# A change to a kernel

A Trainium2 kernel in raw Bass. Each change is traced through the code before it is run; then its result is given, and at the end why.

## The inputs

From the reference program:

~~~python
kernel_name = 'mk_perceiver_d1_seqx_r4_85c551'
~~~

The reference program's inputs, by name, type and shape:

~~~text
x: float32 [64, 32, 256]
ctx_1024: float32 [64, 257, 256]
L0_xattn_Wq: float32 [256, 256]
L0_xattn_bq: float32 [256]
L0_xattn_Wk: float32 [256, 256]
L0_xattn_bk: float32 [256]
L0_xattn_Wv: float32 [256, 256]
L0_xattn_bv: float32 [256]
L0_attn_Wq: float32 [256, 256]
L0_attn_bq: float32 [256]
L0_attn_Wk: float32 [256, 256]
L0_attn_bk: float32 [256]
L0_attn_Wv: float32 [256, 256]
L0_attn_bv: float32 [256]
L0_attn_Wo: float32 [256, 256]
L0_attn_bo: float32 [256]
L0_ffn_gate_W: float32 [256, 8]
L0_ffn_W1: float32 [8, 256, 512]
L0_ffn_b1: float32 [8, 512]
L0_ffn_W2: float32 [8, 512, 256]
L0_ffn_b2: float32 [8, 256]
~~~

## The kernel

This version passes the check below. Parts that the changes do not touch are left out, as marked.

~~~python
from contextlib import ExitStack
import numpy as np
import concourse.bass as bass
from concourse import mybir
ALU = mybir.AluOpType
ACT = mybir.ActivationFunctionType
AX = mybir.AxisListType
F32 = mybir.dt.float32
BF16 = mybir.dt.bfloat16
I32 = mybir.dt.int32
U32 = mybir.dt.uint32
P = 128
B, T, D = 64, 32, 256
S = 257
H, DH = 16, 16
E, HID = 8, 512
N = B * T
GB = P // T
G = N // P
DC = D // P
SK = (S - 1) // P
HC = P // DH
HQ = P // T
TOP = 2
TILES = (N * TOP - E) // P + E
LOOK = 8
RING = 4
TABLE = -(-TILES // LOOK) * LOOK
SLOTS = E * N + TABLE * P
ROPE_BASE = 10000.0
LN_EPS = 1e-5
MASKED = -1e30
C_IDENT = 0
C_ROPE = C_IDENT + P
C_HEAD = C_ROPE + T
C_VHEAD = C_HEAD + HC
C_CAUSAL = C_VHEAD + HQ
C_EXPERT = C_CAUSAL + T
C_FIRST = C_EXPERT + E
C_TOKEN = C_FIRST + E
C_TILE = C_TOKEN + 1
C_FULL = C_TILE + TABLE
C_EARLIER = C_FULL + N // P
C_UP_TO = C_EARLIER + P
C_END = C_UP_TO + E * E
def shape_constants():
# ... lines 47 to 54 left out
    c[:, C_CAUSAL:C_CAUSAL + T] = np.where(np.arange(T)[None, :] > (p % T)[:, None], MASKED, 0.0)
    c[:, C_EXPERT:C_EXPERT + E] = np.arange(E)
    c[:, C_FIRST:C_FIRST + E] = np.arange(E) * N
    c[:, C_TOKEN] = p
    c[:, C_TILE:C_TILE + TABLE] = np.arange(TABLE)
    c[:, C_FULL:C_FULL + N // P] = np.arange(N // P) * P
    c[:, C_EARLIER:C_EARLIER + P] = p[:, None] < p[None, :]
    c[:, C_UP_TO:C_END] = np.tri(E).reshape(1, E * E)
    return c
def empty_slots():
    slots = np.zeros((SLOTS, 2), np.int32)
    slots[:, 0] = N + np.arange(SLOTS) % P
    return slots
class Group:
    def __init__(self, i, c):
        self.i, self.c, self.p = i, c, c % 2
    def count(self, before=0):
        return self.i * 2 + (self.c + 1 - before)
    def visits(self):
        return self.i + (self.c // 2 + 1)
    def index(self):
        return self.i * 2 + self.c
class Tile:
    def __init__(self, i, c):
        self.i, self.c, self.pair, self.ring, self.slot = i, c, c % 2, c % RING, c % LOOK
    def index(self):
        return self.i * LOOK + self.c
    def count(self, before=0):
        return self.i * LOOK + (self.c + 1 - before)
    def ring_visits(self):
        return self.i * (LOOK // RING) + (self.c // RING + 1)
    def slot_visits(self):
        return self.i + (self.c // LOOK + 1)
    def ahead(self, n):
        return Tile(self.i, self.c + n)
def tiles(engine, step):
    whole = (TILES - RING) // LOOK
    for c in range(LOOK):
        t = Tile(0, c)
        step(t, *(t.ahead(k) for k in (1, 2, RING)))
    with engine.Fori(1, whole) as i:
        for c in range(LOOK):
            t = Tile(i, c)
            step(t, *(t.ahead(k) for k in (1, 2, RING)))
    for n in range(whole * LOOK, TILES):
        t = Tile(n // LOOK, n % LOOK)
        step(t, *(t.ahead(k) if n + k < TILES else None for k in (1, 2, RING)))
def wait(engine, semaphore, value):
    if not (isinstance(value, int) and value <= 0):
        engine.wait_ge(semaphore, value)
def pipeline(engine, slot):
    def groups(i, u, known):
        return [Group(i, u - lag) if not known or 0 <= 2 * i + u - lag < G else None for lag in (0, 1, 2, 3, -1)]
    for t in range(4):
        slot(*groups(t // 2, t % 2, True))
    with engine.Fori(2, G // 2 - 1) as i:
        for u in range(2):
            slot(*groups(i, u, False))
    for t in range(G - 2, G + 3):
        slot(*groups(t // 2, t % 2, True))
def run(*steps):
    for step, group in steps:
        if group is not None:
            step(group)
def wait_apart(engine, semaphore, value, passed):
    wait(engine, semaphore, value)
    if not isinstance(value, int):
        engine.sem_inc(passed, 1)
def perceiver_layer(nc, x, ctx, consts, slots_init, xWq, xbq, xWk, xbk, xWvT, xbv, WqT, bq, WkT, bk, WvT, bv, WoT, bo,
                    gate_W, W1, b1, W2, b2, out):
    SCALE = float(D) ** -0.5
    ATT_SCALE = float(DH) ** -0.5
    with ExitStack() as stack:
        slots = nc.dram_tensor("slots", (SLOTS, 2), I32, kind="Internal").ap()
        normed_rows = nc.dram_tensor("normed_rows", (N + P, D), F32, kind="Internal").ap()
        def sb(name, shape, dt=F32):
            return stack.enter_context(nc.sbuf_tensor(name, shape, dt))
        def ps(name, shape=(P, 512), dt=F32):
            return stack.enter_context(nc.psum_tensor(name, list(shape), dt))
        def sem(name):
            return stack.enter_context(nc.semaphore(name))
        cst = sb("cst", [P, C_END])
# ... lines 137 to 186 left out
        k_heads = sb("k_heads", [P, DC, GB, HC * T])
# ... lines 188 to 195 left out
        yT = sb("yT", [P, DC, P])
        x2 = sb("x2", [P, 2, D])
        xn3 = sb("xn3", [P, 2, D])
        x3 = sb("x3", [P, 2, D])
        xn3T = sb("xn3T", [P, DC, P])
        gate_w = sb("gate_w", [P, DC, E])
        logitsT = sb("logitsT", [E, P])
# ... lines 203 to 216 left out
        own_place = sb("own_place", [P, TOP, E])
        place = sb("place", [P, TOP])
        place_slot = sb("place_slot", [P, TOP], I32)
        token = sb("token", [P, 2])
        slot_row = sb("slot_row", [P, TOP, 2], I32)
        counts = sb("counts", [1, E])
        started = sb("started", [1, E, N // P])
        tile_count = sb("tile_count", [1, E])
        up_to = sb("up_to", [1, E, E])
        tile_end = sb("tile_end", [1, E])
        row_skip = sb("row_skip", [1, E])
        passed = sb("passed", [1, TABLE, E])
        passed_rows = sb("passed_rows", [1, TABLE, E])
        tile_expert = sb("tile_expert", [1, 2, TABLE])
        tile_row = sb("tile_row", [1, 2, TABLE])
        table = sb("table", [1, 2, TABLE], I32)
        w1 = sb("w1", [P, E, DC, HID])
        w2 = sb("w2", [P, E, HID // P, D])
        b1_cols = sb("b1_cols", [P, E, HID // P])
        w1_now = sb("w1_now", [P, 2, DC, HID])
        b2_rows = sb("b2_rows", [P, E, D])
        ids = sb("ids", [P, LOOK, 2], I32)
        reused = ctxT[:].rearrange("p g b c s -> p (g b c s)")
        widths = (RING * D, 2 * D, 2 * D, 2 * HID, 2 * HID)
        xg, xgT, exp_out, hid, hid_relu = (reused[:, sum(widths[:n]):sum(widths[:n + 1])] for n in range(len(widths)))
# ... lines 242 to 244 left out
        hid = hid.rearrange("p (t c n) -> p t c n", t=2, c=HID // P)
        hid_relu = hid_relu.rearrange("p (t c n) -> p t c n", t=2, c=HID // P)
        exp_scaled = sb("exp_scaled", [P, 2, D])
        turn = [ps("turn0"), ps("turn1")]
        xa = [ps("xa0"), ps("xa1")]
        sa = [ps("sa0"), ps("sa1"), ps("sa2")]
        gp = ps("gp")
        exp_bank = [sa[2], gp]
        consts_in, xw_in, xb_in, sw_in, rows_in = (sem(n) for n in ("consts_in", "xw_in", "xb_in", "sw_in", "rows_in"))
        x_loaded = [sem("x_loaded0"), sem("x_loaded1")]
        ctx_loaded = [sem("ctx_loaded0"), sem("ctx_loaded1")]
        out_stored = [sem("out_stored0"), sem("out_stored1")]
        ones_set, power_set, fused, fused_copied, fused_bias, bias_copied = (
            sem(n) for n in ("ones_set", "power_set", "fused", "fused_copied", "fused_bias", "bias_copied"))
        names = ("stats1 mv1 eps1 rstd1 xn1 xn1T_ps xn1T_ready x_bv_ready qbk0 qbk_ready qkT_ps qkT_ready "
# ... lines 260 to 265 left out
                 "xn3T_ps xn3T_ready logitsT_ps logitsT_ready logits_ps logit_bias_ready gate_exp_ready "
                 "gate_recip gates_ready top_gates_ready top_index top_expert_ready chosen_ready routed_ready "
                 "routed_sum rank_ps places_ready place_ready place_slot_ready top_sum_ready top_recip row_ready token_ready "
                 "counts_ps counts_ready started_ready tile_count_ready up_to_ready tile_end_ready row_skip_ready passed_ready "
                 "passed_rows_ready tile_sums table_ready "
                 "xgT_ps xgT_ready w1_ready hid_ps hid_biased hid_ready exp_ps exp_out_ready exp_scaled_ready")
        rows_stored = [sem("rows_stored0"), sem("rows_stored1")]
        slots_empty, spare_set, spare_stored, gate_in, w1_in, w2_in, exp_b_in, tri_ready = (
            sem(n) for n in ("slots_empty", "spare_set", "spare_stored", "gate_in", "w1_in", "w2_in", "exp_b_in", "tri_ready"))
        scattered = sem("scattered")
        ids_loaded = [sem(f"ids_loaded{n}") for n in range(LOOK)]
        gathered = [sem(f"gathered{n}") for n in range(RING)]
        added = sem("added")
        dve_passed, pool_passed, pe_passed = sem("dve_passed"), sem("pool_passed"), sem("pe_passed")
        s = {n: sem(n) for n in names.split()}
        block = stack.enter_context(nc.Block())
        def as_heads(ap, h, w):
            return ap.rearrange("p (h w) -> p h w", h=h, w=w)
        @block.sync
        def _(sp):
            sp.dma_start(raw_wq[:], xWq.rearrange("(c p) d -> p c d", p=P)).then_inc(xw_in, 16)
            sp.dma_start(raw_wk[:], xWk.rearrange("(c p) d -> p c d", p=P)).then_inc(xw_in, 16)
            def load_x(g):
                sp.dma_start(x_in[:, g.p], x[bass.ds(g.index() * P, P)]).then_inc(x_loaded[g.p], 16)
            def load_context(g):
                src = ctx[bass.ds(g.index() * GB, GB)]
# ... lines 292 to 313 left out
            sp.dma_start(gate_w[:], gate_W.rearrange("(c p) e -> p c e", p=P)).then_inc(gate_in, 16)
            sp.dma_start(slots.rearrange("(a b) c -> a (b c)", a=P), slots_init.rearrange("(a b) c -> a (b c)", a=P)).then_inc(slots_empty, 16)
            load(Group(0, 1))
            with nc.allow_non_contiguous_dma(reason="bias columns"):
                for m in range(HID // P):
                    sp.dma_start(b1_cols[:, :, m], b1[:, m * P:(m + 1) * P].rearrange("e p -> p e")).then_inc(exp_b_in, 16)
            sp.wait_ge(spare_set, 1)
            sp.dma_start(out[N:N + P], exp_scaled[:, 0]).then_inc(spare_stored, 16)
            sp.dma_start(normed_rows[N:N + P], exp_scaled[:, 0]).then_inc(spare_stored, 16)
            def store(d):
                sp.wait_ge(s["xn3_ready"], d.count())
                sp.dma_start(normed_rows[bass.ds(d.index() * P, P)], xn3[:, d.p]).then_inc(rows_stored[d.p], 16)
                sp.wait_ge(s["x3_ready"], d.count())
                sp.dma_start(out[bass.ds(d.index() * P, P)], x3[:, d.p]).then_inc(out_stored[d.p], 16)
            def load_expert(a):
                src, w, weights_in = (W1, w1, w1_in) if a.p == 0 else (W2, w2, w2_in)
                e = bass.ds(a.i + a.c // 2, 1)
                sp.dma_start(w[:, e].rearrange("p e c n -> p (e c) n"), src[e].rearrange("e (c p) n -> p (e c) n", p=P)).then_inc(weights_in, 16)
                if a.p == 1:
                    sp.dma_start(b2_rows[:, e].rearrange("p e n -> p (e n)"), b2[e].broadcast_to([P, D])).then_inc(exp_b_in, 16)
# ... lines 334 to 340 left out
            def first_slot(t):
                return sp.value_load(table[0:1, 1, bass.ds(t.index(), 1)], min_val=0, max_val=SLOTS - P)
            def load_ids(t, first):
                sp.dma_start(ids[:, t.slot], slots[bass.ds(first, P)]).then_inc(ids_loaded[t.slot], 16)
# ... lines 345 to 349 left out
            with sp.Fori(0, (TABLE - LOOK) // LOOK) as i:
                for c in range(LOOK):
                    t = Tile(i, c)
                    sp.wait_ge(added, t.count() * 16)
                    load_ids(t.ahead(LOOK), first_slot(t.ahead(LOOK)))
            for n in range(TILES, TABLE):
                sp.wait_ge(ids_loaded[n % LOOK], 16 * (TABLE // LOOK))
            sp.wait_ge(added, 16 * TILES)
        @block.gpsimd
        def _(pool):
            nc.gpsimd.memset(ones[:], 1.0).then_inc(ones_set, 1)
            nc.gpsimd.memset(eps[:], LN_EPS)
            nc.gpsimd.memset(power[:], -0.5).then_inc(power_set, 1)
            pool.wait_ge(power_set, 1)
            nc.gpsimd.memset(exp_scaled[:, 0], 0.0).then_inc(spare_set, 1)
# ... lines 365 to 367 left out
            def rstd_of(g, n):
                pool.wait_ge(s[f"mv{n}"], g.count())
                nc.gpsimd.tensor_tensor(var_eps[:, n - 1], mean_var[:, n - 1, 1:2], eps[:], ALU.add).then_inc(s[f"eps{n}"], 1)
                pool.wait_ge(s[f"eps{n}"], g.count())
                nc.gpsimd.tensor_tensor(rstd[:, n - 1], var_eps[:, n - 1], power[:], ALU.pow).then_inc(s[f"rstd{n}"], 1)
            def residual1(g):
                pool.wait_ge(x_loaded[g.p], g.visits() * 16)
                nc.gpsimd.tensor_tensor(x_bv[:, g.p], x_in[:, g.p], xbv_rows[:], ALU.add).then_inc(s["x_bv_ready"], 1)
# ... lines 376 to 384 left out
            def less_largest(b):
                pool.wait_ge(s["att_max_ready"], b.count())
                nc.gpsimd.tensor_tensor(att_sub[:], att[:], att_max[:].unsqueeze(2).broadcast_to([P, H, T]),
                                        ALU.subtract).then_inc(s["att_sub_ready"], 1)
            def residual2(a):
                pool.wait_ge(s["x1_ready"], a.count())
                nc.gpsimd.tensor_tensor(x1_bo[:, a.p], x1[:, a.p], bo_rows[:], ALU.add).then_inc(s["x1_bo_ready"], 1)
            def residual3(d):
                pool.wait_ge(s["xn3_ready"], d.count())
                if not (isinstance(d.i, int) and d.index() < 2):
                    pool.wait_ge(out_stored[d.p], d.visits() * 16 - 16)
                nc.gpsimd.tensor_tensor(x3[:, d.p], x2[:, d.p], xn3[:, d.p], ALU.add).then_inc(s["x3_ready"], 1)
            def scatter(c):
                if isinstance(c.i, int) and c.index() == 0:
                    pool.wait_ge(slots_empty, 16)
                pool.wait_ge(s["row_ready"], c.count())
                wait_apart(pool, s["place_slot_ready"], c.count(), pool_passed)
                for k in range(TOP):
                    nc.gpsimd.indirect_dma_start(
                        out=slots, out_offset=bass.IndirectOffsetOnAxis(ap=place_slot[:, k:k + 1], axis=0),
                        in_=slot_row[:, k], in_offset=None).then_inc(scattered, 16)
            def slot(a, b, d, c, f):
                run((key_heads, b), (lambda g: rstd_of(g, 1), f), (lambda g: rstd_of(g, 3), d), (less_largest, b), (residual3, d),
                    (residual1, f), (lambda g: rstd_of(g, 2), a), (residual2, a), (scatter, c))
            pipeline(pool, slot)
            for sm in rows_stored + out_stored:
                pool.wait_ge(sm, 16 * (G // 2))
            pool.wait_ge(spare_stored, 32)
            def gather(t):
                wait_apart(pool, ids_loaded[t.slot], t.slot_visits() * 16, pool_passed)
                nc.gpsimd.indirect_dma_start(
                    out=xg[:, t.ring], out_offset=None, in_=normed_rows,
                    in_offset=bass.IndirectOffsetOnAxis(ap=ids[:, t.slot, 0:1], axis=0)).then_inc(gathered[t.ring], 16)
            for n in range(RING):
                gather(Tile(0, n))
            def step(t, following, after, ahead):
                if ahead is not None:
                    pool.wait_ge(s["xgT_ps"], t.count())
                    gather(ahead)
                pool.wait_ge(s["exp_scaled_ready"], t.count())
                wait_apart(pool, added, t.count(1) * 16, pool_passed)
                nc.gpsimd.indirect_dma_start(
                    out=out, out_offset=bass.IndirectOffsetOnAxis(ap=ids[:, t.slot, 0:1], axis=0),
                    in_=exp_scaled[:, t.pair], in_offset=None, compute_op=ALU.add).then_inc(added, 16)
            tiles(pool, step)
        @block.scalar
        def _(act):
            act.wait_ge(fused, 1)
            nc.scalar.activation(wqk[:], xa[0][:].rearrange("p (c d) -> p c d", c=DC), ACT.Copy, scale=SCALE).then_inc(fused_copied, 1)
            def copy_out(dst, bank, cols, ready, done, g):
                act.wait_ge(s[ready], g.count())
                nc.scalar.copy(dst, bank[:, 0:cols]).then_inc(s[done], 1)
# ... lines 437 to 441 left out
            def turned(g, b):
                act.wait_ge(s["turned"], g.count(1) * 5 + (b + 1))
                nc.scalar.copy(ctxT[:, g.p, b, :, 0:S - 1], turn[b % 2][:].rearrange("p (c k) -> p c k", c=DC)).then_inc(s["ctxT_ready"], 1)
            def turned_last(g):
                act.wait_ge(s["turned"], g.count(1) * 5 + 5)
                nc.scalar.copy(ctxT[:, g.p, :, :, S - 1],
                               turn[0][:, 0:2 * P].rearrange("p (c b t) -> p b c t", c=DC, b=GB)[:, :, :, 0]).then_inc(s["ctxT_ready"], 1)
# ... lines 449 to 451 left out
            def flat(ap):
                return ap[:].rearrange("p c t -> p (c t)")
            def norm1T(a):
                copy_out(flat(xn1T), xa[0], D, "xn1T_ps", "xn1T_ready", a)
            def norm2T(b):
                copy_out(flat(xn2T), sa[0], D, "xn2T_ps", "xn2T_ready", b)
            def norm3T(c):
                copy_out(flat(xn3T), gp, D, "xn3T_ps", "xn3T_ready", c)
            def queries(a):
                if isinstance(a.i, int) and a.index() == 0:
                    act.wait_ge(bias_copied, 3)
                with_bias(qkT, xa[1], bqk, "qkT_ps", "qkT_ready", a)
# ... lines 464 to 478 left out
            def cross_exp(a):
                act.wait_ge(s["ebias_ready"], a.count())
                nc.scalar.activation(probs[:], xa[0][:, 0:S], ACT.Exp, bias=ebias[:],
                                     accum_out=ssum[:, 0:1]).then_inc(s["probs_ready"], 1)
            def cross_probsT(a):
                copy_out(flat(probsT), xa[1], D, "probsT_ps", "probsT_ready", a)
            def cross_mixT(a):
                copy_out(flat(mixT), xa[0], D, "mixT_ps", "mixT_ready", a)
            def gates_exp(c):
                act.wait_ge(s["logit_bias_ready"], c.count())
                nc.scalar.activation(gate_exp[:], gp[:, 3 * P:3 * P + E], ACT.Exp, bias=logit_bias[:],
                                     accum_out=gate_sum[:, 0:1]).then_inc(s["gate_exp_ready"], 1)
            def self_exp(b):
                act.wait_ge(s["att_sub_ready"], b.count())
                nc.scalar.activation(att_exp[:], att_sub[:], ACT.Exp, scale=ATT_SCALE).then_inc(s["att_exp_ready"], 1)
            def self_weightsT(d):
                copy_out(flat(attT), sa[2], 512, "attT_ps", "attT_ready", d)
            def self_yT(d):
                copy_out(flat(yT), sa[2], D, "yT_ps", "yT_ready", d)
# ... lines 498 to 509 left out
            def current_w1(t):
                e = act.value_load(table[0:1, 0, bass.ds(t.index(), 1)], min_val=0, max_val=E - 1)
                wait(act, s["hid_ps"], t.count(2))
                nc.scalar.copy(w1_now[:, t.pair].unsqueeze(1), w1[:, bass.ds(e, 1)]).then_inc(s["w1_ready"], 1)
            def expert_xT(t):
                act.wait_ge(s["xgT_ps"], t.count())
                nc.scalar.copy(xgT[:, t.pair], turn[t.pair][:, 0:D].rearrange("p (c t) -> p c t", c=DC)).then_inc(s["xgT_ready"], 1)
# ... lines 517 to 520 left out
            expert_xT(Tile(0, 0))
            expert_xT(Tile(0, 1))
            tiles(act, step)
        @block.vector
        def _(dve):
            dve.wait_ge(consts_in, 16)
            nc.vector.tensor_copy(v_heads[:, :, :, :, DH].rearrange("p b c h -> p (b c) h"),
                                  vhead_mask.unsqueeze(1).broadcast_to([P, GB * H // HQ, HQ]))
            def norm(g, n, src):
                nc.vector.bn_stats(stats[:, n - 1], src).then_inc(s[f"stats{n}"], 1)
            def mean_of(g, n):
                wait_apart(dve, s[f"stats{n}"], g.count(), dve_passed)
                nc.vector.bn_aggr(mean_var[:, n - 1], stats[:, n - 1]).then_inc(s[f"mv{n}"], 1)
            def normed(g, n, src, dst, done):
                dve.wait_ge(s[f"rstd{n}"], g.count())
                nc.vector.tensor_scalar(dst, src, mean_var[:, n - 1, 0:1], rstd[:, n - 1], ALU.subtract, ALU.mult).then_inc(s[done], 1)
            def norm1(g):
                dve.wait_ge(x_loaded[g.p], g.visits() * 16)
                norm(g, 1, x_in[:, g.p])
            def normed1(g):
                normed(g, 1, x_in[:, g.p], xn1[:, g.p], "xn1")
            def bias_score(g):
                dve.wait_ge(s["xn1"], g.count())
                nc.vector.tensor_tensor_reduce(out=xn1_bk[:], in0=xn1[:, g.p], in1=wqbk_rows[:], scale=1.0, scalar=0.0,
                                               op0=ALU.mult, op1=ALU.add, accum_out=qbk[:, g.p, 0:1]).then_inc(s["qbk0"], 1)
            def bias_score_end(g):
                dve.wait_ge(s["qbk0"], g.count())
                nc.vector.tensor_tensor(qbk[:, g.p, 1:2], qbk[:, g.p, 0:1], bqbk[:], ALU.add).then_inc(s["qbk_ready"], 1)
# ... lines 549 to 565 left out
            def gate_sum_of(c):
                dve.wait_ge(s["gate_exp_ready"], c.count())
                nc.vector.reciprocal(gate_sum[:, 1:2], gate_sum[:, 0:1]).then_inc(s["gate_recip"], 1)
            def gates_of(c):
                dve.wait_ge(s["gate_recip"], c.count())
                nc.vector.tensor_scalar(gates[:], gate_exp[:], gate_sum[:, 1:2], None, ALU.mult).then_inc(s["gates_ready"], 1)
            def largest_gates(c):
                wait_apart(dve, s["gates_ready"], c.count(), dve_passed)
                nc.vector.max(top_gates[:], gates[:]).then_inc(s["top_gates_ready"], 1)
            def largest_experts(c):
                wait_apart(dve, s["top_gates_ready"], c.count(), dve_passed)
                nc.vector.max_index(top_experts[:], top_gates[:], gates[:]).then_inc(s["top_index"], 1)
                nc.vector.tensor_scalar(top_sum[:, 0:1], top_gates[:, 0:1], top_gates[:, 1:2], 1e-8, ALU.add, ALU.add).then_inc(s["top_sum_ready"], 1)
# ... lines 579 to 588 left out
            def routed_rows(c):
                dve.wait_ge(s["chosen_ready"], c.count() * TOP)
                nc.vector.tensor_tensor(routed[:], chosen[:, 0], chosen[:, 1], ALU.add).then_inc(s["routed_ready"], 1)
            def slot_rows(c):
                wait(dve, scattered, c.count(1) * (16 * TOP))
                dve.wait_ge(s["top_recip"], c.count())
                nc.vector.tensor_scalar(slot_row[:, :, 1].bitcast(F32), top_gates[:, 0:TOP], top_sum[:, 1:2], None, ALU.mult)
                nc.vector.tensor_copy(slot_row[:, :, 0], token[:, 0:1].broadcast_to([P, TOP])).then_inc(s["row_ready"], 1)
                dve.wait_ge(s["routed_ready"], c.count())
                nc.vector.tensor_tensor(routed_before[:, 1 - c.p], routed_before[:, c.p], routed[:], ALU.add).then_inc(s["routed_sum"], 1)
                dve.wait_ge(s["row_ready"], c.count())
                nc.vector.tensor_scalar(token[:, 0:1], token[:, 0:1], float(P), None, ALU.add).then_inc(s["token_ready"], 1)
            def gate_places(c):
                dve.wait_ge(s["rank_ps"], c.count())
                nc.vector.tensor_tensor(places[:], gp[:, 3 * P + E:3 * P + 2 * E], cst[:, C_FIRST:C_FIRST + E], ALU.add).then_inc(s["places_ready"], 1)
            def own_places(c):
                dve.wait_ge(s["places_ready"], c.count())
                for k in range(TOP):
                    nc.vector.tensor_tensor_reduce(out=own_place[:, k], in0=chosen[:, k], in1=places[:], scale=1.0, scalar=0.0,
                                                   op0=ALU.mult, op1=ALU.add, accum_out=place[:, k:k + 1]).then_inc(s["place_ready"], 1)
            def own_slots(c):
                dve.wait_ge(s["place_ready"], c.count() * TOP)
                nc.vector.tensor_copy(place_slot[:], place[:]).then_inc(s["place_slot_ready"], 1)
            nc.vector.tensor_copy(token[:, 0:1], cst[:, C_TOKEN:C_TOKEN + 1]).then_inc(s["token_ready"], 1)
            def keys_queries(b):
                if isinstance(b.i, int) and b.index() == 0:
                    dve.wait_ge(sw_in, 16 * 8)
                dve.wait_ge(s["qk_ps"], b.count())
                rotated(b, sa[0], D, 1, kT, "kT_ready")
                rotated(b, sa[0], 0, 0, qT, "qT_ready")
# ... lines 619 to 624 left out
            def logits_rows(c):
                dve.wait_ge(s["logitsT_ps"], c.count())
                nc.vector.tensor_copy(logitsT[:], gp[0:E, 2 * P:3 * P]).then_inc(s["logitsT_ready"], 1)
            def cross_largest(a):
                dve.wait_ge(s["scores"], a.count())
                nc.vector.tensor_reduce(smax[:], xa[0][:, 0:S], AX.X, ALU.max, negate=True).then_inc(s["smax_ready"], 1)
            def cross_bias(a):
                dve.wait_ge(s["smax_ready"], a.count())
                nc.vector.tensor_scalar(ebias[:], smax[:], qbk[:, a.p, 1:2], qbk[:, a.p, 1:2], ALU.subtract, ALU.add).then_inc(s["ebias_ready"], 1)
# ... lines 634 to 639 left out
            def self_masked(b):
                dve.wait_ge(s["att_ps"], b.count())
                nc.vector.tensor_tensor(att[:], as_heads(sa[0][:], H, T), causal.unsqueeze(1).broadcast_to([P, H, T]),
                                        ALU.add).then_inc(s["att_masked"], 1)
            def self_largest(b):
                dve.wait_ge(s["att_masked"], b.count())
                nc.vector.tensor_reduce(att_max[:], att[:], AX.X, ALU.max).then_inc(s["att_max_ready"], 1)
            def logits_largest(c):
                dve.wait_ge(s["logits_ps"], c.count())
                nc.vector.tensor_reduce(logit_bias[:], gp[:, 3 * P:3 * P + E], AX.X, ALU.max, negate=True).then_inc(s["logit_bias_ready"], 1)
            def cross_sum(a):
                dve.wait_ge(s["probs_ready"], a.count())
                nc.vector.reciprocal(ssum[:, 1:2], ssum[:, 0:1]).then_inc(s["recip1"], 1)
            def cross_mix(a):
                dve.wait_ge(s["mix_ps"], a.count())
                nc.vector.scalar_tensor_tensor(out=mix[:], in0=ctx_last[:, a.p], scalar=probs[:, S - 1:S],
                                               in1=xa[0][:, 0:D], op0=ALU.mult, op1=ALU.add).then_inc(s["mix_ready"], 1)
# ... lines 657 to 662 left out
            def norm2(a):
                dve.wait_ge(s["x1_ready"], a.count())
                norm(a, 2, x1[:, a.p])
            def self_sums(d):
                heads = sa[2][:, 0:H * (DH + 1)].rearrange("p (h w) -> p h w", w=DH + 1)
                dve.wait_ge(s["y_ps"], d.count())
                nc.vector.reciprocal(att_scale[:], heads[:, :, DH]).then_inc(s["att_scale_ready"], 1)
# ... lines 670 to 678 left out
            def norm3(d):
                dve.wait_ge(s["x2_ready"], d.count())
                norm(d, 3, x2[:, d.p])
            def normed2(a):
                normed(a, 2, x1[:, a.p], xn2[:], "xn2_ready")
# ... lines 684 to 694 left out
                    (lambda g: mean_of(g, 2), a), (own_places, c), (own_slots, c), (normed2, a))
            pipeline(dve, slot)
            dve.wait_ge(s["counts_ps"], 1)
            nc.vector.tensor_copy(counts[:], sa[0][0:1, 0:E]).then_inc(s["counts_ready"], 1)
            dve.wait_ge(s["counts_ready"], 1)
            nc.vector.tensor_tensor(started[:], counts[:].unsqueeze(2).broadcast_to([1, E, N // P]),
                                    cst[0:1, C_FULL:C_FULL + N // P].unsqueeze(1).broadcast_to([1, E, N // P]),
                                    ALU.is_gt).then_inc(s["started_ready"], 1)
            dve.wait_ge(s["started_ready"], 1)
            nc.vector.tensor_reduce(tile_count[:], started[:], AX.X, ALU.add).then_inc(s["tile_count_ready"], 1)
            dve.wait_ge(s["tile_count_ready"], 1)
            nc.vector.tensor_tensor(up_to[:], tile_count[:].unsqueeze(1).broadcast_to([1, E, E]),
                                    cst[0:1, C_UP_TO:C_UP_TO + E * E].rearrange("p (a b) -> p a b", a=E), ALU.mult).then_inc(s["up_to_ready"], 1)
            dve.wait_ge(s["up_to_ready"], 1)
            nc.vector.tensor_reduce(tile_end[:], up_to[:], AX.X, ALU.add).then_inc(s["tile_end_ready"], 1)
            nc.vector.tensor_scalar(row_skip[:], tile_count[:], -float(P), float(N), ALU.mult, ALU.add).then_inc(s["row_skip_ready"], 1)
            dve.wait_ge(s["tile_end_ready"], 1)
            tile_number = cst[0:1, C_TILE:C_TILE + TABLE]
            nc.vector.tensor_tensor(passed[:], tile_number.unsqueeze(2).broadcast_to([1, TABLE, E]),
                                    tile_end[:].unsqueeze(1).broadcast_to([1, TABLE, E]), ALU.is_ge).then_inc(s["passed_ready"], 1)
            dve.wait_ge(s["passed_ready"], 1)
            dve.wait_ge(s["row_skip_ready"], 1)
            nc.vector.tensor_tensor(passed_rows[:], passed[:], row_skip[:].unsqueeze(1).broadcast_to([1, TABLE, E]),
                                    ALU.mult).then_inc(s["passed_rows_ready"], 1)
            nc.vector.tensor_reduce(tile_expert[:, 0], passed[:], AX.X, ALU.add).then_inc(s["tile_sums"], 1)
            dve.wait_ge(s["passed_rows_ready"], 1)
            nc.vector.tensor_reduce(tile_row[:, 0], passed_rows[:], AX.X, ALU.add).then_inc(s["tile_sums"], 1)
            dve.wait_ge(s["tile_sums"], 2)
            nc.vector.tensor_scalar(table[:, 0], tile_expert[:, 0], float(E - 1), None, ALU.min)
            nc.vector.scalar_tensor_tensor(out=table[:, 1], in0=tile_number, scalar=float(P), in1=tile_row[:, 0],
                                           op0=ALU.mult, op1=ALU.add).then_inc(s["table_ready"], 1)
            dve.wait_ge(s["table_ready"], 1)
            dve.wait_ge(exp_b_in, (E + HID // P) * 16)
            def expert_of(t):
                return dve.value_load(table[0:1, 0, bass.ds(t.index(), 1)], min_val=0, max_val=E - 1)
            def hidden(t):
                e = expert_of(t)
                dve.wait_ge(s["hid_ps"], t.count())
                nc.vector.tensor_tensor(hid[:, t.pair].unsqueeze(1), xa[t.pair][:].rearrange("p (e c n) -> p e c n", e=1, c=HID // P),
                                        b1_cols[:, bass.ds(e, 1)].unsqueeze(3).broadcast_to([P, 1, HID // P, P]), ALU.add).then_inc(s["hid_biased"], 1)
            def step(t, following, after, ahead):
                if following is not None:
                    hidden(following)
                e = expert_of(t)
                dve.wait_ge(s["exp_ps"], t.count())
                nc.vector.tensor_tensor(exp_out[:, t.pair].unsqueeze(1), exp_bank[t.pair][:, 0:D].unsqueeze(1), b2_rows[:, bass.ds(e, 1)], ALU.add).then_inc(s["exp_out_ready"], 1)
                dve.wait_ge(s["exp_out_ready"], t.count())
                wait(dve, added, t.count(2) * 16)
                nc.vector.tensor_scalar(exp_scaled[:, t.pair], exp_out[:, t.pair], ids[:, t.slot, 1:2].bitcast(F32), None, ALU.mult).then_inc(s["exp_scaled_ready"], 1)
            hidden(Tile(0, 0))
            tiles(dve, step)
        @block.tensor
        def _(pe):
            mm = nc.tensor.matmul
            def transposes(bank, src, n=DC):
# ... lines 750 to 770 left out
            def turn_last(g):
                pe.wait_ge(s["ctxT_ready"], g.count(1) * 5 + 3)
                transposes(turn[0], ctx_last[:, g.p]).then_inc(s["turned"], 1)
# ... lines 774 to 795 left out
            def norm1T(a):
                pe.wait_ge(s["xn1"], a.count())
                transposes(xa[0], xn1[:, a.p]).then_inc(s["xn1T_ps"], 1)
            def norm2T(b):
                pe.wait_ge(s["xn2_ready"], b.count())
                transposes(sa[0], xn2[:]).then_inc(s["xn2T_ps"], 1)
# ... lines 802 to 825 left out
            def logits(c):
                wait_apart(pe, s["logitsT_ready"], c.count(), pe_passed)
                nc.tensor.transpose(gp[:, 3 * P:3 * P + E], logitsT[:], ident[0:E, 0:E]).then_inc(s["logits_ps"], 1)
# ... lines 829 to 842 left out
            def cross_probsT(a):
                pe.wait_ge(s["probs_ready"], a.count())
                transposes(xa[1], probs[:], SK).then_inc(s["probsT_ps"], 1)
# ... lines 846 to 852 left out
            def cross_mixT(a):
                pe.wait_ge(s["mix_ready"], a.count())
                transposes(xa[0], mix[:]).then_inc(s["mixT_ps"], 1)
# ... lines 856 to 895 left out
            def self_yT(d):
                pe.wait_ge(s["y_ready"], d.count())
                transposes(sa[2], y[:]).then_inc(s["yT_ps"], 1)
# ... lines 899 to 914 left out
            def expert_of(t):
                return pe.value_load(table[0:1, 0, bass.ds(t.index(), 1)], min_val=0, max_val=E - 1)
            for _ in range(25):
                nc.tensor.transpose(turn[1][:, 0:P], ident, ident)
            def turn_rows(t):
                pe.wait_ge(gathered[t.ring], t.ring_visits() * 16)
                transposes(turn[t.pair], xg[:, t.ring]).then_inc(s["xgT_ps"], 1)
# ... lines 922 to 943 left out
def kernel(x, ctx_1024, L0_xattn_Wq, L0_xattn_bq, L0_xattn_Wk, L0_xattn_bk, L0_xattn_Wv, L0_xattn_bv,
# ... lines 945 to 959 left out
    for name, a in arrays.items():
        a = np.ascontiguousarray(a)
        in_map[f"in_{name}"] = a
        args.append(nc.dram_tensor(f"in_{name}", a.shape, mybir.dt.from_np(a.dtype), kind="ExternalInput").ap())
    out = nc.dram_tensor("out", (N + P, D), F32, kind="ExternalOutput").ap()
# ... lines 965 to 968 left out
~~~

## The check

Each version is built for the chip and then run in the instruction-level simulator with its race detector on. The run must end, and the outputs must be finite and agree with the reference within bounds. A version can fail by a data race, a semaphore race, a deadlock, NaN or inf, wrong values, a read of memory that it has not written, or a refusal by the build. The simulator fills memory that was never written with NaN and refuses most reads of bytes that still belong to an earlier tile.

## Change 1, to the kernel above

~~~diff
--- before.py
+++ after.py
@@ -27,6 +27,8 @@
 RING = 4
 TABLE = -(-TILES // LOOK) * LOOK
 SLOTS = E * N + TABLE * P
+COMBINE = 8
+GC = G // COMBINE
 ROPE_BASE = 10000.0
 LN_EPS = 1e-5
 MASKED = -1e30
@@ -38,7 +40,7 @@
 C_EXPERT = C_CAUSAL + T
 C_FIRST = C_EXPERT + E
 C_TOKEN = C_FIRST + E
-C_TILE = C_TOKEN + 1
+C_TILE = C_TOKEN + TOP * 2
 C_FULL = C_TILE + TABLE
 C_EARLIER = C_FULL + N // P
 C_UP_TO = C_EARLIER + P
@@ -55,15 +57,18 @@
     c[:, C_CAUSAL:C_CAUSAL + T] = np.where(np.arange(T)[None, :] > (p % T)[:, None], MASKED, 0.0)
     c[:, C_EXPERT:C_EXPERT + E] = np.arange(E)
     c[:, C_FIRST:C_FIRST + E] = np.arange(E) * N
-    c[:, C_TOKEN] = p
+    for k in range(TOP):
+        c[:, C_TOKEN + 2 * k] = p
+        c[:, C_TOKEN + 2 * k + 1] = p + k * N
     c[:, C_TILE:C_TILE + TABLE] = np.arange(TABLE)
     c[:, C_FULL:C_FULL + N // P] = np.arange(N // P) * P
     c[:, C_EARLIER:C_EARLIER + P] = p[:, None] < p[None, :]
     c[:, C_UP_TO:C_END] = np.tri(E).reshape(1, E * E)
     return c
 def empty_slots():
-    slots = np.zeros((SLOTS, 2), np.int32)
+    slots = np.zeros((SLOTS, 3), np.int32)
     slots[:, 0] = N + np.arange(SLOTS) % P
+    slots[:, 2] = TOP * N + np.arange(SLOTS) % P
     return slots
 class Group:
     def __init__(self, i, c):
@@ -85,6 +90,8 @@
         return self.i * (LOOK // RING) + (self.c // RING + 1)
     def slot_visits(self):
         return self.i + (self.c // LOOK + 1)
+    def pair_visits(self, before=0):
+        return self.i * (LOOK // 2) + (self.c // 2 + 1 - before)
     def ahead(self, n):
         return Tile(self.i, self.c + n)
 def tiles(engine, step):
@@ -125,7 +132,8 @@
     SCALE = float(D) ** -0.5
     ATT_SCALE = float(DH) ** -0.5
     with ExitStack() as stack:
-        slots = nc.dram_tensor("slots", (SLOTS, 2), I32, kind="Internal").ap()
+        slots = nc.dram_tensor("slots", (SLOTS, 3), I32, kind="Internal").ap()
+        choice_rows = nc.dram_tensor("choice_rows", (TOP * N + P, D), F32, kind="Internal").ap()
         normed_rows = nc.dram_tensor("normed_rows", (N + P, D), F32, kind="Internal").ap()
         def sb(name, shape, dt=F32):
             return stack.enter_context(nc.sbuf_tensor(name, shape, dt))
@@ -196,7 +204,7 @@
         yT = sb("yT", [P, DC, P])
         x2 = sb("x2", [P, 2, D])
         xn3 = sb("xn3", [P, 2, D])
-        x3 = sb("x3", [P, 2, D])
+        x3 = sb("x3", [P, G, D])
         xn3T = sb("xn3T", [P, DC, P])
         gate_w = sb("gate_w", [P, DC, E])
         logitsT = sb("logitsT", [E, P])
@@ -217,8 +225,8 @@
         own_place = sb("own_place", [P, TOP, E])
         place = sb("place", [P, TOP])
         place_slot = sb("place_slot", [P, TOP], I32)
-        token = sb("token", [P, 2])
-        slot_row = sb("slot_row", [P, TOP, 2], I32)
+        token = sb("token", [P, TOP, 2])
+        slot_row = sb("slot_row", [P, TOP, 3], I32)
         counts = sb("counts", [1, E])
         started = sb("started", [1, E, N // P])
         tile_count = sb("tile_count", [1, E])
@@ -233,9 +241,9 @@
         w1 = sb("w1", [P, E, DC, HID])
         w2 = sb("w2", [P, E, HID // P, D])
         b1_cols = sb("b1_cols", [P, E, HID // P])
-        w1_now = sb("w1_now", [P, 2, DC, HID])
+        w1_now = k_heads[:].rearrange("p c b k -> p (c b k)").rearrange("p (t c n) -> p t c n", t=2, c=DC)
         b2_rows = sb("b2_rows", [P, E, D])
-        ids = sb("ids", [P, LOOK, 2], I32)
+        ids = sb("ids", [P, LOOK, 3], I32)
         reused = ctxT[:].rearrange("p g b c s -> p (g b c s)")
         widths = (RING * D, 2 * D, 2 * D, 2 * HID, 2 * HID)
         xg, xgT, exp_out, hid, hid_relu = (reused[:, sum(widths[:n]):sum(widths[:n + 1])] for n in range(len(widths)))
@@ -245,6 +253,7 @@
         hid = hid.rearrange("p (t c n) -> p t c n", t=2, c=HID // P)
         hid_relu = hid_relu.rearrange("p (t c n) -> p t c n", t=2, c=HID // P)
         exp_scaled = sb("exp_scaled", [P, 2, D])
+        choices = w1[:].rearrange("p e c n -> p (e c n)").rearrange("p (k g d) -> p k g d", k=TOP, g=G)
         turn = [ps("turn0"), ps("turn1")]
         xa = [ps("xa0"), ps("xa1")]
         sa = [ps("sa0"), ps("sa1"), ps("sa2")]
@@ -253,7 +262,7 @@
         consts_in, xw_in, xb_in, sw_in, rows_in = (sem(n) for n in ("consts_in", "xw_in", "xb_in", "sw_in", "rows_in"))
         x_loaded = [sem("x_loaded0"), sem("x_loaded1")]
         ctx_loaded = [sem("ctx_loaded0"), sem("ctx_loaded1")]
-        out_stored = [sem("out_stored0"), sem("out_stored1")]
+        out_stored = sem("out_stored")
         ones_set, power_set, fused, fused_copied, fused_bias, bias_copied = (
             sem(n) for n in ("ones_set", "power_set", "fused", "fused_copied", "fused_bias", "bias_copied"))
         names = ("stats1 mv1 eps1 rstd1 xn1 xn1T_ps xn1T_ready x_bv_ready qbk0 qbk_ready qkT_ps qkT_ready "
@@ -266,21 +275,24 @@
                  "xn3T_ps xn3T_ready logitsT_ps logitsT_ready logits_ps logit_bias_ready gate_exp_ready "
                  "gate_recip gates_ready top_gates_ready top_index top_expert_ready chosen_ready routed_ready "
                  "routed_sum rank_ps places_ready place_ready place_slot_ready top_sum_ready top_recip row_ready token_ready "
-                 "counts_ps counts_ready started_ready tile_count_ready up_to_ready tile_end_ready row_skip_ready passed_ready "
-                 "passed_rows_ready tile_sums table_ready "
-                 "xgT_ps xgT_ready w1_ready hid_ps hid_biased hid_ready exp_ps exp_out_ready exp_scaled_ready")
+                 "counts_ps table_step table_ready "
+                 "xgT_ps xgT_ready w1_ready hid_ps hid_biased hid_ready exp_ps exp_out_ready exp_scaled_ready first_added combined")
         rows_stored = [sem("rows_stored0"), sem("rows_stored1")]
         slots_empty, spare_set, spare_stored, gate_in, w1_in, w2_in, exp_b_in, tri_ready = (
             sem(n) for n in ("slots_empty", "spare_set", "spare_stored", "gate_in", "w1_in", "w2_in", "exp_b_in", "tri_ready"))
         scattered = sem("scattered")
         ids_loaded = [sem(f"ids_loaded{n}") for n in range(LOOK)]
         gathered = [sem(f"gathered{n}") for n in range(RING)]
-        added = sem("added")
+        scattered_out = [sem("scattered_out0"), sem("scattered_out1")]
+        choice_loaded = [sem(f"choice_loaded{n}") for n in range(COMBINE)]
         dve_passed, pool_passed, pe_passed = sem("dve_passed"), sem("pool_passed"), sem("pe_passed")
         s = {n: sem(n) for n in names.split()}
         block = stack.enter_context(nc.Block())
         def as_heads(ap, h, w):
             return ap.rearrange("p (h w) -> p h w", h=h, w=w)
+        def load_choice(engine, k, q):
+            rows = choice_rows[k * N + q * GC * P:k * N + (q + 1) * GC * P]
+            engine.dma_start(choices[:, k, q * GC:(q + 1) * GC], rows.rearrange("(g p) d -> p g d", p=P)).then_inc(choice_loaded[q], 16)
         @block.sync
         def _(sp):
             sp.dma_start(raw_wq[:], xWq.rearrange("(c p) d -> p c d", p=P)).then_inc(xw_in, 16)
@@ -318,13 +330,10 @@
                 for m in range(HID // P):
                     sp.dma_start(b1_cols[:, :, m], b1[:, m * P:(m + 1) * P].rearrange("e p -> p e")).then_inc(exp_b_in, 16)
             sp.wait_ge(spare_set, 1)
-            sp.dma_start(out[N:N + P], exp_scaled[:, 0]).then_inc(spare_stored, 16)
             sp.dma_start(normed_rows[N:N + P], exp_scaled[:, 0]).then_inc(spare_stored, 16)
             def store(d):
                 sp.wait_ge(s["xn3_ready"], d.count())
                 sp.dma_start(normed_rows[bass.ds(d.index() * P, P)], xn3[:, d.p]).then_inc(rows_stored[d.p], 16)
-                sp.wait_ge(s["x3_ready"], d.count())
-                sp.dma_start(out[bass.ds(d.index() * P, P)], x3[:, d.p]).then_inc(out_stored[d.p], 16)
             def load_expert(a):
                 src, w, weights_in = (W1, w1, w1_in) if a.p == 0 else (W2, w2, w2_in)
                 e = bass.ds(a.i + a.c // 2, 1)
@@ -350,11 +359,19 @@
             with sp.Fori(0, (TABLE - LOOK) // LOOK) as i:
                 for c in range(LOOK):
                     t = Tile(i, c)
-                    sp.wait_ge(added, t.count() * 16)
+                    sp.wait_ge(scattered_out[t.pair], t.pair_visits() * 16)
                     load_ids(t.ahead(LOOK), first_slot(t.ahead(LOOK)))
             for n in range(TILES, TABLE):
                 sp.wait_ge(ids_loaded[n % LOOK], 16 * (TABLE // LOOK))
-            sp.wait_ge(added, 16 * TILES)
+            for n in (TILES - 2, TILES - 1):
+                sp.wait_ge(scattered_out[n % 2], Tile(0, n).pair_visits() * 16)
+            for q in range(COMBINE):
+                load_choice(sp, 0, q)
+            for q in range(COMBINE):
+                sp.wait_ge(s["combined"], q + 1)
+                sp.dma_start(out[q * GC * P:(q + 1) * GC * P].rearrange("(g p) d -> p g d", p=P),
+                             x3[:, q * GC:(q + 1) * GC]).then_inc(out_stored, 16)
+            sp.wait_ge(out_stored, 16 * COMBINE)
         @block.gpsimd
         def _(pool):
             nc.gpsimd.memset(ones[:], 1.0).then_inc(ones_set, 1)
@@ -391,9 +408,7 @@
                 nc.gpsimd.tensor_tensor(x1_bo[:, a.p], x1[:, a.p], bo_rows[:], ALU.add).then_inc(s["x1_bo_ready"], 1)
             def residual3(d):
                 pool.wait_ge(s["xn3_ready"], d.count())
-                if not (isinstance(d.i, int) and d.index() < 2):
-                    pool.wait_ge(out_stored[d.p], d.visits() * 16 - 16)
-                nc.gpsimd.tensor_tensor(x3[:, d.p], x2[:, d.p], xn3[:, d.p], ALU.add).then_inc(s["x3_ready"], 1)
+                nc.gpsimd.tensor_tensor(x3[:, bass.ds(d.index(), 1)], x2[:, d.p].unsqueeze(1), xn3[:, d.p].unsqueeze(1), ALU.add).then_inc(s["x3_ready"], 1)
             def scatter(c):
                 if isinstance(c.i, int) and c.index() == 0:
                     pool.wait_ge(slots_empty, 16)
@@ -407,9 +422,9 @@
                 run((key_heads, b), (lambda g: rstd_of(g, 1), f), (lambda g: rstd_of(g, 3), d), (less_largest, b), (residual3, d),
                     (residual1, f), (lambda g: rstd_of(g, 2), a), (residual2, a), (scatter, c))
             pipeline(pool, slot)
-            for sm in rows_stored + out_stored:
+            for sm in rows_stored:
                 pool.wait_ge(sm, 16 * (G // 2))
-            pool.wait_ge(spare_stored, 32)
+            pool.wait_ge(spare_stored, 16)
             def gather(t):
                 wait_apart(pool, ids_loaded[t.slot], t.slot_visits() * 16, pool_passed)
                 nc.gpsimd.indirect_dma_start(
@@ -421,11 +436,10 @@
                 if ahead is not None:
                     pool.wait_ge(s["xgT_ps"], t.count())
                     gather(ahead)
-                pool.wait_ge(s["exp_scaled_ready"], t.count())
-                wait_apart(pool, added, t.count(1) * 16, pool_passed)
+                wait_apart(pool, s["exp_scaled_ready"], t.count(), pool_passed)
                 nc.gpsimd.indirect_dma_start(
-                    out=out, out_offset=bass.IndirectOffsetOnAxis(ap=ids[:, t.slot, 0:1], axis=0),
-                    in_=exp_scaled[:, t.pair], in_offset=None, compute_op=ALU.add).then_inc(added, 16)
+                    out=choice_rows, out_offset=bass.IndirectOffsetOnAxis(ap=ids[:, t.slot, 2:3], axis=0),
+                    in_=exp_scaled[:, t.pair], in_offset=None).then_inc(scattered_out[t.pair], 16)
             tiles(pool, step)
         @block.scalar
         def _(act):
@@ -521,6 +535,10 @@
             expert_xT(Tile(0, 0))
             expert_xT(Tile(0, 1))
             tiles(act, step)
+            for n in (TILES - 2, TILES - 1):
+                act.wait_ge(scattered_out[n % 2], Tile(0, n).pair_visits() * 16)
+            for q in range(COMBINE):
+                load_choice(act, 1, q)
         @block.vector
         def _(dve):
             dve.wait_ge(consts_in, 16)
@@ -593,11 +611,11 @@
                 wait(dve, scattered, c.count(1) * (16 * TOP))
                 dve.wait_ge(s["top_recip"], c.count())
                 nc.vector.tensor_scalar(slot_row[:, :, 1].bitcast(F32), top_gates[:, 0:TOP], top_sum[:, 1:2], None, ALU.mult)
-                nc.vector.tensor_copy(slot_row[:, :, 0], token[:, 0:1].broadcast_to([P, TOP])).then_inc(s["row_ready"], 1)
+                nc.vector.tensor_copy(slot_row[:, :, 0:3:2], token[:]).then_inc(s["row_ready"], 1)
                 dve.wait_ge(s["routed_ready"], c.count())
                 nc.vector.tensor_tensor(routed_before[:, 1 - c.p], routed_before[:, c.p], routed[:], ALU.add).then_inc(s["routed_sum"], 1)
                 dve.wait_ge(s["row_ready"], c.count())
-                nc.vector.tensor_scalar(token[:, 0:1], token[:, 0:1], float(P), None, ALU.add).then_inc(s["token_ready"], 1)
+                nc.vector.tensor_scalar(token[:], token[:], float(P), None, ALU.add).then_inc(s["token_ready"], 1)
             def gate_places(c):
                 dve.wait_ge(s["rank_ps"], c.count())
                 nc.vector.tensor_tensor(places[:], gp[:, 3 * P + E:3 * P + 2 * E], cst[:, C_FIRST:C_FIRST + E], ALU.add).then_inc(s["places_ready"], 1)
@@ -609,7 +627,7 @@
             def own_slots(c):
                 dve.wait_ge(s["place_ready"], c.count() * TOP)
                 nc.vector.tensor_copy(place_slot[:], place[:]).then_inc(s["place_slot_ready"], 1)
-            nc.vector.tensor_copy(token[:, 0:1], cst[:, C_TOKEN:C_TOKEN + 1]).then_inc(s["token_ready"], 1)
+            nc.vector.tensor_copy(token[:], cst[:, C_TOKEN:C_TOKEN + TOP * 2].rearrange("p (k c) -> p k c", k=TOP)).then_inc(s["token_ready"], 1)
             def keys_queries(b):
                 if isinstance(b.i, int) and b.index() == 0:
                     dve.wait_ge(sw_in, 16 * 8)
@@ -695,31 +713,30 @@
                     (lambda g: mean_of(g, 2), a), (own_places, c), (own_slots, c), (normed2, a))
             pipeline(dve, slot)
             dve.wait_ge(s["counts_ps"], 1)
-            nc.vector.tensor_copy(counts[:], sa[0][0:1, 0:E]).then_inc(s["counts_ready"], 1)
-            dve.wait_ge(s["counts_ready"], 1)
+            nc.vector.tensor_copy(counts[:], sa[0][0:1, 0:E]).then_inc(s["table_step"], 1)
+            dve.wait_ge(s["table_step"], 1)
             nc.vector.tensor_tensor(started[:], counts[:].unsqueeze(2).broadcast_to([1, E, N // P]),
                                     cst[0:1, C_FULL:C_FULL + N // P].unsqueeze(1).broadcast_to([1, E, N // P]),
-                                    ALU.is_gt).then_inc(s["started_ready"], 1)
-            dve.wait_ge(s["started_ready"], 1)
-            nc.vector.tensor_reduce(tile_count[:], started[:], AX.X, ALU.add).then_inc(s["tile_count_ready"], 1)
-            dve.wait_ge(s["tile_count_ready"], 1)
+                                    ALU.is_gt).then_inc(s["table_step"], 1)
+            dve.wait_ge(s["table_step"], 2)
+            nc.vector.tensor_reduce(tile_count[:], started[:], AX.X, ALU.add).then_inc(s["table_step"], 1)
+            dve.wait_ge(s["table_step"], 3)
             nc.vector.tensor_tensor(up_to[:], tile_count[:].unsqueeze(1).broadcast_to([1, E, E]),
-                                    cst[0:1, C_UP_TO:C_UP_TO + E * E].rearrange("p (a b) -> p a b", a=E), ALU.mult).then_inc(s["up_to_ready"], 1)
-            dve.wait_ge(s["up_to_ready"], 1)
-            nc.vector.tensor_reduce(tile_end[:], up_to[:], AX.X, ALU.add).then_inc(s["tile_end_ready"], 1)
-            nc.vector.tensor_scalar(row_skip[:], tile_count[:], -float(P), float(N), ALU.mult, ALU.add).then_inc(s["row_skip_ready"], 1)
-            dve.wait_ge(s["tile_end_ready"], 1)
+                                    cst[0:1, C_UP_TO:C_UP_TO + E * E].rearrange("p (a b) -> p a b", a=E), ALU.mult).then_inc(s["table_step"], 1)
+            dve.wait_ge(s["table_step"], 4)
+            nc.vector.tensor_reduce(tile_end[:], up_to[:], AX.X, ALU.add).then_inc(s["table_step"], 1)
+            nc.vector.tensor_scalar(row_skip[:], tile_count[:], -float(P), float(N), ALU.mult, ALU.add).then_inc(s["table_step"], 1)
+            dve.wait_ge(s["table_step"], 5)
             tile_number = cst[0:1, C_TILE:C_TILE + TABLE]
             nc.vector.tensor_tensor(passed[:], tile_number.unsqueeze(2).broadcast_to([1, TABLE, E]),
-                                    tile_end[:].unsqueeze(1).broadcast_to([1, TABLE, E]), ALU.is_ge).then_inc(s["passed_ready"], 1)
-            dve.wait_ge(s["passed_ready"], 1)
-            dve.wait_ge(s["row_skip_ready"], 1)
+                                    tile_end[:].unsqueeze(1).broadcast_to([1, TABLE, E]), ALU.is_ge).then_inc(s["table_step"], 1)
+            dve.wait_ge(s["table_step"], 7)
             nc.vector.tensor_tensor(passed_rows[:], passed[:], row_skip[:].unsqueeze(1).broadcast_to([1, TABLE, E]),
-                                    ALU.mult).then_inc(s["passed_rows_ready"], 1)
-            nc.vector.tensor_reduce(tile_expert[:, 0], passed[:], AX.X, ALU.add).then_inc(s["tile_sums"], 1)
-            dve.wait_ge(s["passed_rows_ready"], 1)
-            nc.vector.tensor_reduce(tile_row[:, 0], passed_rows[:], AX.X, ALU.add).then_inc(s["tile_sums"], 1)
-            dve.wait_ge(s["tile_sums"], 2)
+                                    ALU.mult).then_inc(s["table_step"], 1)
+            nc.vector.tensor_reduce(tile_expert[:, 0], passed[:], AX.X, ALU.add).then_inc(s["table_step"], 1)
+            dve.wait_ge(s["table_step"], 8)
+            nc.vector.tensor_reduce(tile_row[:, 0], passed_rows[:], AX.X, ALU.add).then_inc(s["table_step"], 1)
+            dve.wait_ge(s["table_step"], 10)
             nc.vector.tensor_scalar(table[:, 0], tile_expert[:, 0], float(E - 1), None, ALU.min)
             nc.vector.scalar_tensor_tensor(out=table[:, 1], in0=tile_number, scalar=float(P), in1=tile_row[:, 0],
                                            op0=ALU.mult, op1=ALU.add).then_inc(s["table_ready"], 1)
@@ -739,10 +756,17 @@
                 dve.wait_ge(s["exp_ps"], t.count())
                 nc.vector.tensor_tensor(exp_out[:, t.pair].unsqueeze(1), exp_bank[t.pair][:, 0:D].unsqueeze(1), b2_rows[:, bass.ds(e, 1)], ALU.add).then_inc(s["exp_out_ready"], 1)
                 dve.wait_ge(s["exp_out_ready"], t.count())
-                wait(dve, added, t.count(2) * 16)
+                wait(dve, scattered_out[t.pair], t.pair_visits(1) * 16)
                 nc.vector.tensor_scalar(exp_scaled[:, t.pair], exp_out[:, t.pair], ids[:, t.slot, 1:2].bitcast(F32), None, ALU.mult).then_inc(s["exp_scaled_ready"], 1)
             hidden(Tile(0, 0))
             tiles(dve, step)
+            dve.wait_ge(s["x3_ready"], G)
+            for q in range(COMBINE):
+                part = slice(q * GC, (q + 1) * GC)
+                dve.wait_ge(choice_loaded[q], 16 * TOP)
+                nc.vector.tensor_tensor(choices[:, 0, part], choices[:, 0, part], choices[:, 1, part], ALU.add).then_inc(s["first_added"], 1)
+                dve.wait_ge(s["first_added"], q + 1)
+                nc.vector.tensor_tensor(x3[:, part], x3[:, part], choices[:, 0, part], ALU.add).then_inc(s["combined"], 1)
         @block.tensor
         def _(pe):
             mm = nc.tensor.matmul
~~~

### Trace

1. The hunks, in order.
 - Constants: `COMBINE = 8`, `GC = 2`; the token block of `cst` grows from 1 to `TOP * 2` columns; `empty_slots` gets a third column, `TOP * N + p`.
 - `pair_visits` is added. DRAM `slots` has 3 columns; DRAM `choice_rows` (4224, 256) is new.
 - SBUF: `x3` holds 16 groups; `token` is [P,2,2]; `slot_row` and `ids` have 3 columns; `w1_now` overlays `k_heads`; `choices` overlays `w1`.
 - Semaphores: one `out_stored`; nine table names become `table_step`; `first_added`, `combined`, `scattered_out[2]` and `choice_loaded[8]` are new; `added` goes.
 - Sync: the spare and per-group stores to `out` go; waits use `scattered_out`; choice loads and final stores are added.
 - Pool: `residual3` indexes `x3` dynamically; the output scatter becomes plain, into `choice_rows`.
 - Act: tail choice loads. DVE: token copies, table waits, the `exp_scaled` wait, the final combine.

2. Shapes. N=2048, G=16, E=8; TILES = 4088//128 + 8 = 39; TABLE = 40; SLOTS = 21504 = 128*168, so the `slots` initialisation still splits. `k_heads` is 2*4*256 = 2048 floats per partition, and `w1_now` needs 2*2*512 = 2048. `w1` is 8*2*512 = 8192 and `choices` 2*16*256 = 8192. Both overlays fit exactly, in fp32.

3. Space. `x3` grows by 14 KiB, the separate `w1_now` of 8 KiB goes, and the rest adds under 100 bytes: about +6 KiB per partition. Many allocations are left out, so the total cannot be formed. Semaphores: -1 for `out_stored`, -9+1 for the table, +2, +1, +8: net +2. The Trainium skill gives 256 on the core, of which some are reserved; the names printed, with about six unseen lines, suggest under 200. No overflow is shown.

4. Token indices. `token[p,k] = (p, p + k*2048)`, and every group adds 128 to all four values. Group 0 gives rows 0..127 and 2048..2175; group 15 gives 1920..2047 and 3968..4095. `slot_row[:, :, 0:3:2]` selects columns 0 and 2, shape [P,2,2], matching `token[:]`; column 1 keeps the weight. All 4096 rows of `choice_rows` therefore get one writer each before they are loaded. Padding goes to 4096..4223, inside 4224 rows. Values are below 2^24, so the fp32 arithmetic is exact. The +128 still waits on `row_ready`.

5. Is `table_step` met by the right increments? In program order: counts 1, started 2, tile_count 3, up_to 4, tile_end 5, row_skip 6, passed 7, passed_rows 8, tile_expert 9, tile_row 10. `passed` waits 5 and reads tile_end. `passed_rows` waits 7, covering 6 and 7. `tile_row` waits 8, and the table waits 10. Could row_skip supply the fifth count in place of tile_end? Both come from VectorE, whose queue the Trainium skill calls strict FIFO, and neither overtakes the other. Every number matches its producer.

6. `scattered_out`. Tiles 0 and 1 skip the DVE wait (`pair_visits(1)` = 0). Tile 2 waits pair 0 >= 16, tile 10 (i=1, c=2) waits (4+1)*16 = 80, after tiles 0,2,4,6,8. Tile 38 waits 19*16, after 19 earlier even tiles. Since `exp_scaled_ready` of t+2 follows the scatter of t, only one DMA per semaphore is in flight. That answers the shared-semaphore hazard between DMAs. The final waits are Tile(0,37): 19*16 and Tile(0,38): 20*16, both exact.

7. `ids` reuse. Sync loads t+8 only after `scattered_out[t.pair]` reaches t's count; the last is tile 31 with 16*16, loading entry 39. Gather and DVE reads of t precede that scatter. `ids_loaded[7]` must reach 80: five loads, slots 7, 15, 23, 31, 39.

8. Pool's `added` wait is removed. Do two scatters overlap in DRAM? Real rows are unique, but padding rows 4096+p recur. Once experts end, trailing tiles such as 37 and 38, if unused, write identical spare rows; they are on different semaphores, and nothing printed makes scatter 38 wait for 37. The Trainium skill states that DMAs on one queue are not ordered in completion. So the unordered double write is real in principle. Its bytes are never read: `load_choice` covers rows 0..4095 only. Does the race detector resolve indirect destinations by row? The passing code issues the two `slots` scatters (k=0,1) unordered as well, with distinct rows, so a whole-tensor check that ignores queues is excluded; a row-exact check is not. This stays open as a risk.

9. Removed waits on `x3_ready` and `out_stored`. `x3` is no longer reused, so its overwrite wait is unnecessary. `x2[d.p]` is read by `residual3(d)`: is its rewrite for d+2 still ordered? In a Pool slot `residual3(t-2)` precedes `residual2(t)`, which supplies `x1_bo` for group t, and `rstd_of(g, 3)` for t follows two slots later still. `self_end` and `normed3` are left out, but the Pool chain into them is printed. Pool cores take their shares in order, so `x1_bo_ready`, raised by `residual2(t)`, covers `residual3(t-2)` too. `rows_stored` still reaches 128 on each parity before gathering, and implies `xn3_ready` 16.

10. Spare DMA: only one increment remains, and Pool waits 16. The DVE's first overwrite of `exp_scaled[:, 0]` follows a gather issued after that wait. `out[N:N+P]` is no longer written. The reference result has N rows and the return lines are left out; those extra rows must be cut off before comparison, though a finiteness scan of the whole tensor cannot be excluded.

11. `w1_now` over `k_heads`. The last `k_heads` reader is PE in group 15's self scores; PE raises `counts_ps` after the pipeline, DVE then raises `table_ready`, and the tile's expert number comes from that table. The Act wait on it sits in unseen lines, but the table load itself could not have worked without it.

12. `choices` over `w1`. The last `w1` read is Act's `current_w1` for tile 38, feeding hid, exp, `exp_scaled`, then scatter 38. Both loading engines wait on both `scattered_out` finals, so each load follows all `w1` reads and all row writes.

13. Combine. `choice_loaded[q]` gets 16 from sync and 16 from Act; DVE waits 32, the full total, so arrival order is immaterial. `x3_ready` >= 16 covers all Pool writes. q=0 raises `first_added` to 1 before the second add reads; q=7 raises it to 8. `combined` q+1 releases each store, and the end waits `out_stored` 128. `x3[:, bass.ds(d.index(), 1)]` and its inputs are all [P,1,256] in SBUF, legal for GpSimd. DMA rows of 256 floats are contiguous.

14. No cycle appears: tail loads need scatters, DVE needs loads and `x3_ready`, sync stores need DVE. The riskiest new access is the padded scatter of step 8, which no line orders between neighbouring tiles; output values are protected by the load range `k * N + q * GC * P` up to row 4095. Space and the unwritten tail of `out` are lesser doubts. The forecast leans to a pass, with a data race on the spare rows as the chief alternative.

Verdict before the run: it passes the check (chance of passing: 66 in 100).

### Result

The version failed with a data race.

~~~text
RaceCondition: Single-core race (core 0)
WRITE(choice_rows) without proper synchronization with prior op WRITE(choice_rows) that updates scattered_out0 to 288, but this WRITE only waited on scattered_out0 >= 272. Both are SDMA packets (numbered per (queue, engine) ring, over the whole run, in the order their producers registered them): prior is packet #105 on SWDGE queue 0 (qPoolDynamic) engine 8; current is packet #106 on SWDGE queue 0 (qPoolDynamic) engine 8: same ring (engine 8), but no packet from #105 up to (not including) #106 carries DMB or WB, and a bit on the later packet itself orders nothing before it. Remedy: DMB or WB on [cut]
Prior Instruction I-1082 :  PL DMACopy out=[dt.float32@choice_rows_set:[[256, 4224], [1, 256]]] in=[dt.float32@exp_scaled_set:[[512, 128], [1, 256]], dt.int32@ids_set+8:[[24, 128], [1, 1]], R[Pool_last_index_1080]] queue=qPoolDynamic mode=Copy oob_is_err=True cce_op=AluOpType.bypass single_packet=False ant_dge_precooked=False  update:S[scattered_out0]+=16
Current Instruction I-1086 :  PL DMACopy out=[dt.float32@choice_rows_set:[[256, 4224], [1, 256]]] in=[dt.float32@exp_scaled_set+256:[[512, 128], [1, 256]], dt.int32@ids_set+11:[[24, 128], [1, 1]], R[Pool_last_index_1084]] queue=qPoolDynamic mode=Copy oob_is_err=True cce_op=AluOpType.bypass single_packet=False ant_dge_precooked=False  update:S[scattered_out1]+=16
~~~

## Trying a fix

Step 8 found it: I-1082 and I-1086 scatter tiles 34 and 35 through ids_set+8 and +11. The second waited scattered_out0 >= 272, tile 32's count, not tile 34's 288. Likely shared spare rows need one destination per slot. The remedy text is cut.

~~~diff
--- before.py
+++ after.py
@@ -69,5 +69,5 @@
     slots = np.zeros((SLOTS, 3), np.int32)
     slots[:, 0] = N + np.arange(SLOTS) % P
-    slots[:, 2] = TOP * N + np.arange(SLOTS) % P
+    slots[:, 2] = TOP * N + np.arange(SLOTS)
     return slots
 class Group:
@@ -134,5 +134,5 @@
     with ExitStack() as stack:
         slots = nc.dram_tensor("slots", (SLOTS, 3), I32, kind="Internal").ap()
-        choice_rows = nc.dram_tensor("choice_rows", (TOP * N + P, D), F32, kind="Internal").ap()
+        choice_rows = nc.dram_tensor("choice_rows", (TOP * N + SLOTS, D), F32, kind="Internal").ap()
         normed_rows = nc.dram_tensor("normed_rows", (N + P, D), F32, kind="Internal").ap()
         def sb(name, shape, dt=F32):
~~~

Each slot names its own spare row and the tiles read disjoint slot blocks, so no two output scatters share a row and none needs another wait. The largest row is 25599, inside 25600. choice_rows grows to 25 MiB of DRAM. Remaining doubts are whether the detector resolves rows here, as the paired slots scatters suggest, and a fault in the combine tail, including the unwritten end of out. A pass is likely. Chance of passing: 84 in 100.

The patched version passed the check.

The run confirms that one spare row per slot ends the reported race; neither hunk was tested alone, and the patched version was not run on a chip. The patch cures the fault: no two scattered rows coincide, and neighbouring scatters may still overlap. It gives up DRAM, 25600 rows for 4224. Pool could instead wait on the other parity's `scattered_out` before each scatter, at the cost of that overlap.

## Why change 1 failed

In the passing kernel `wait_apart(pool, added, t.count(1) * 16, pool_passed)` held each output scatter until the previous one had landed. Change 1 dropped it, and what remains orders a scatter behind the one two tiles back only.

The deciding rule is that two writes of one row need an order between them, and the Trainium skill says that the writes of two DMAs through one engine have none without a wait on the first one's completion.

On a chip only the checker would object: `load_choice` reads rows 0 to 4095, so the order of the spare writes reaches no output.

The trace in hindsight. Step 8 found the pair type: "So the unordered double write is real in principle." It then left the matter open on whether the detector resolves rows, and step 14 discounted it because "output values are protected". The check lists a data race as a failure by itself, whether or not the bytes are read, so that protection could not support a pass.

Step 8's own argument, that the two `slots` scatters pass unordered with distinct rows, left a row-exact detector as the natural reading, under which equal padding rows collide.

The example of tiles 37 and 38 was also too narrow. A partly filled tile followed by an unused one collides as well. The arithmetic was printed: 4096 routed rows fill 32 tiles' worth, while `TILES` is 39, so neighbouring tiles with common padding lanes arise under nearly every routing.

The doubts about space and the unwritten rows of `out` apply equally to the patched version, and did not fail it.

To carry over. When a serialising wait between indirect scatters is removed, check that the destination rows of tiles in flight together are distinct, padding rows included, or that another wait orders the writes of a shared row; rows that are never read still count as a race for this checker.
